# A change to a kernel

A Trainium2 kernel in raw Bass. Each change is traced through the code before it is run; then its result is given, and at the end why.

## The inputs

From the reference program:

~~~python
kernel_name = 'mk_perceiver_d1_seqx_r4_b1bd10'
~~~

The reference program's inputs, by name, type and shape:

~~~text
x: float32 [32, 64, 256]
ctx_1024: float32 [32, 1601, 256]
L0_xattn_ws_w: float32 [256, 4096]
L0_xattn_sa_wq: float32 [256, 256]
L0_xattn_sa_wk: float32 [256, 256]
L0_xattn_sa_wv: float32 [256, 256]
L0_xattn_qa_q: float32 [64, 256]
L0_xattn_qa_wk: float32 [256, 256]
L0_xattn_qa_wv: float32 [256, 256]
L0_xattn_mn_w: float32 [64, 256]
L0_xattn_hn_w: float32 [64, 256]
L0_attn_Wq: float32 [256, 256]
L0_attn_bq: float32 [256]
L0_attn_Wk1: float32 [256, 256]
L0_attn_bk1: float32 [256]
L0_attn_Wk2: float32 [256, 256]
L0_attn_bk2: float32 [256]
L0_attn_Wv1: float32 [256, 256]
L0_attn_bv1: float32 [256]
L0_attn_Wv2: float32 [256, 256]
L0_attn_bv2: float32 [256]
L0_attn_g1: float32 [16]
L0_attn_g2: float32 [16]
L0_attn_g3: float32 [16]
L0_attn_g4: float32 [16]
L0_attn_ln_g: float32 [256]
L0_attn_ln_b: float32 [256]
L0_attn_Wo: float32 [256, 256]
L0_attn_bo: float32 [256]
L0_ffn_router_weight: float32 [8, 256]
L0_ffn_router_bias: float32 [8]
L0_ffn_gate_up_proj: float32 [8, 1024, 256]
L0_ffn_gate_up_proj_bias: float32 [8, 1024]
L0_ffn_down_proj: float32 [8, 256, 512]
L0_ffn_down_proj_bias: float32 [8, 256]
~~~

## The kernel

This version passes the check below. Parts that the changes do not touch are left out, as marked.

~~~python
import concourse.bass as bass
from concourse import mybir
from contextlib import ExitStack
F32 = mybir.dt.float32
F32R = mybir.dt.float32r
ALU = mybir.AluOpType
ACT = mybir.ActivationFunctionType
AX = mybir.AxisListType
P = 128
B, S, D = 32, 64, 256
CTX = 1601
STRIDE, WIN = 8, 16
NWIN = (CTX + STRIDE - (CTX - WIN) % STRIDE - WIN) // STRIDE + 1
BF = STRIDE * D
NROW = 112
NREST = 96
NBLK = NROW + NREST
NT = 202
# ... lines 19 to 21 left out
CT = CF // P
FT = WIN * D // P
DK = D // P
# ... lines 25 to 27 left out
H = 16
HD = D // H
E = 8
ROWS = B * S
LN_EPS = 1e-5
RMS_EPS = 1.1920929e-07
def cross_attention(nc, io, rows, mean, rstd, ident):
    ctx = ExitStack()
    def sb(name, shape, dt=F32):
        return ctx.enter_context(nc.sbuf_tensor(name, shape, dt))
    def pb(name):
        return ctx.enter_context(nc.psum_tensor(name, [P, 512], F32))
    def sem(name):
        return ctx.enter_context(nc.semaphore(name))
    with ctx:
# ... lines 43 to 52 left out
        w_hi = [sb(f"w_hi{i}", [P, 2, CT, 2, S], F32R) for i in range(2)]
        w_lo = [sb(f"w_lo{i}", [P, 2, CT, 2, S], F32R) for i in range(2)]
# ... lines 55 to 71 left out
        stat = sb("stat", [P, 6])
        mv = sb("mv", [P, 2])
        std = sb("std", [P, 4])
        inv = sb("inv", [P, 3])
# ... lines 76 to 105 left out
        turned = sem("turned")
# ... lines 107 to 127 left out
        def _(sp):
# ... lines 129 to 170 left out
        def _(pool):
            tiles = [n_raw[0][NREST:NROW, 1, :, :], n_raw[1][NREST:NROW, 1, :, :], prob[:, :], ident[:, :]]
# ... lines 173 to 183 left out
        def need(eng, name, t, back=0):
            if not (isinstance(t, int) and t < back):
                eng.wait_ge(s[name], t + 1 - back)
        def row(t):
            return rows[:, bass.ds(t, 1), :].rearrange("p o d -> p (o d)")
        def fold_targets(side, i):
            if side == "g":
                j, = i
                at = slice(8 * (j % 2), 8 * (j % 2) + 8)
# ... lines 193 to 204 left out
        def _(act):
# ... lines 206 to 335 left out
        def _(dve):
# ... lines 337 to 342 left out
            def split_t(t, c):
                dve.wait_ge(t_hi_done, CH * t + (c + 1))
                dve.tensor_tensor(t_lo[c % 2][:, :, :], t_raw[c % 2][:, :, :], t_hi[c % 2][:, :, :].bitcast(F32),
                                  ALU.subtract).then_inc(t_lo_done, 1)
            def split_n(t, c, b):
                dve.wait_ge(n_hi_done, 2 * CH * t + (2 * c + b + 1))
                dve.tensor_tensor(n_lo[b][:, :, :], n_raw[c % 2][:, :, b, :], n_hi[b][:, :, :].bitcast(F32),
                                  ALU.subtract).then_inc(n_lo_done, 1)
            def copy_w(t, c, b):
                dve.wait_ge(w_hi_done, 2 * CH * t + (2 * c + b + 1))
                dve.tensor_tensor(w_lo[c % 2][:, :, :, b, :].rearrange("p h k q -> p k h q"),
                                  ps_v[b][:, :].rearrange("p (k h q) -> p k h q", k=CT, h=2),
                                  w_hi[c % 2][:, :, :, b, :].bitcast(F32).rearrange("p h k q -> p k h q"),
                                  ALU.subtract).then_inc(w_lo_done, 1)
            def softmax(t):
# ... lines 358 to 360 left out
                dve.tensor_tensor(score[0:S, :], ps_s[0:S, 0:NWIN], other[0:S, :], ALU.add).then_inc(added, 1)
                dve.tensor_tensor(score[S:P, :], ps_s[S:P, NT + 1:NT + 1 + NWIN], other[S:P, :],
                                  ALU.add).then_inc(added, 1)
# ... lines 364 to 366 left out
                dve.tensor_scalar(ntop[:, :], top[:, :], -SCALE, None, ALU.mult).then_inc(ntop_done, 1)
            def copy_pt(t):
                dve.wait_ge(exp_done, t + 1)
                dve.reciprocal(rden[:, bass.ds(t, 1)], den[:, :]).then_inc(rden_done, 1)
                dve.wait_ge(pt_hi_done, t + 1)
                dve.tensor_tensor(pt_lo[:, :, :, :, :].rearrange("p k b h q -> p (k b h q)"),
                                  ps_p[0:NROW, :],
                                  pt_hi[:, :, :, :, :].bitcast(F32).rearrange("p k b h q -> p (k b h q)"),
                                  ALU.subtract).then_inc(pt_lo_done, 1)
            def norm_a(t):
                dve.wait_ge(x_landed, 5 * 16)
                need(dve, "mu", t, back=1)
                dve.bn_stats(stat[:, :], row(t)).then_inc(s["st0"], 1)
                dve.wait_ge(x_landed, 5 * 16)
                need(dve, "st0", t)
                dve.bn_aggr(mv[:, :], stat[:, :]).then_inc(s["mv0"], 1)
            def norm_b(t):
                need(dve, "sd1", t)
                need(dve, "sd0", t)
                dve.reciprocal(inv[:, 0:2], std[:, 0:2]).then_inc(s["iv"], 1)
                need(dve, "iv", t)
                dve.tensor_scalar(hn[:, :], row(t), mv[:, 0:1], inv[:, 1:2], ALU.subtract, ALU.mult).then_inc(s["h"], 1)
# ... lines 389 to 391 left out
                dve.tensor_tensor(hn[:, :], hn[:, :], memw[:, :], ALU.add).then_inc(s["hs"], 1)
            def norm_c(t):
                need(dve, "sd2", t)
                dve.reciprocal(inv[:, 2:3], std[:, 2:3]).then_inc(s["iv2"], 1)
# ... lines 396 to 399 left out
                dve.tensor_tensor(row(t), row(t), memw[:, :], ALU.add).then_inc(s["x1"], 1)
                dve.wait_ge(x_landed, 5 * 16)
                need(dve, "x1", t)
                dve.bn_stats(stat[:, :], row(t)).then_inc(s["st1"], 1)
                dve.wait_ge(x_landed, 5 * 16)
                need(dve, "st1", t)
                dve.bn_aggr(mv[:, :], stat[:, :]).then_inc(s["mv1"], 1)
            def norm_d(t):
                need(dve, "mv1", t)
                dve.tensor_copy(mean[:, bass.ds(t, 1)], mv[:, 0:1]).then_inc(s["mu"], 1)
                need(dve, "sd3", t)
                dve.reciprocal(rstd[:, bass.ds(t, 1)], std[:, 3:4]).then_inc(s["rs"], 1)
# ... lines 412 to 453 left out
        def _(pe):
            pe.wait_ge(qa_landed, 48)
            for m in range(DK):
                for k in range(DK):
                    mm = pe.matmul(ps_a[:, m * S:(m + 1) * S], qa_wk[:, k, m * P:(m + 1) * P], qa_q[:, k, :],
                                   start=k == 0, stop=k == DK - 1)
            mm.then_inc(a1_ready, 1)
            pe.wait_ge(a1_copied, 1)
            for n, j, side, i in fold_banks():
# ... lines 463 to 466 left out
                tiles = range(8) if side == "g" else range(2 * i[1], 2 * i[1] + 2)
                rhs = a1 if side == "g" else qa_wv
                width = S if side == "g" else D
                for o, f in enumerate(tiles):
                    for k in range(DK):
                        mm = pe.matmul(ps_fold[n % 4][:, o * width:(o + 1) * width], ws[:, j % 2, k, f * P:(f + 1) * P],
                                       rhs[:, k, :], start=k == 0, stop=k == DK - 1)
                mm.then_inc(fold_ready, 1)
            def scores(t, c):
# ... lines 476 to 478 left out
                for k in range(CT):
                    ft = c * CT + k
                    prods = hi_lo_products(g_hi, g_lo, t_hi[c % 2], t_lo[c % 2])
                    for i, (a, b) in enumerate(prods):
                        mm = pe.matmul(ps_s[:, 0:2 * NT], a[:, ft, :, :], b[:, k, :],
                                       start=ft == 0 and i == 0, stop=ft == CH * CT - 1 and i == 2)
                mm.then_inc(scores_done, 1)
            def blocks(t, c, b):
# ... lines 487 to 492 left out
                for kt in range(2):
                    for x, y in hi_lo_products(pt_hi, pt_lo, n_hi[b], n_lo[b]):
                        mm = pe.matmul(ps_w[b][:, :], x[:, kt, b, :, :], y[:, kt, :], start=i == 0, stop=i == 5)
                        i += 1
                mm.then_inc(pw_done, 1)
            def turn(t, c, b):
                pe.wait_ge(pw_copied, 2 * CH * t + (2 * c + b + 1))
                if not (isinstance(t, int) and t == 0 and c == 0):
                    pe.wait_ge(w_lo_done, 2 * CH * t + (2 * c + b - 1))
                for ft in range(CT):
                    mm = pe.transpose(ps_v[b][:, ft * P:(ft + 1) * P], pw[b][:, ft * P:(ft + 1) * P], ident[:, :])
                mm.then_inc(turned, 1)
            def values(t, c, h):
# ... lines 506 to 509 left out
                for k in range(CT):
                    ft = h * CH * CT + c * CT + k
                    for i, (x, y) in enumerate(hi_lo_products(w_hi[c % 2], w_lo[c % 2], v_hi, v_lo)):
                        mm = pe.matmul(ps_m[:, 0:D], x[:, h, k, :, :], y[:, ft, :],
                                       start=c == 0 and h == 0 and k == 0 and i == 0,
                                       stop=c == CH - 1 and h == 1 and k == CT - 1 and i == 2)
                if h:
                    mm.then_inc(mem_done, 1)
            def transpose_prob(t):
# ... lines 519 to 521 left out
                for kt in range(2):
                    for h in range(2):
                        mm = pe.transpose(ps_p[0:NROW, :].rearrange("p (k b h q) -> p k b h q", k=2, b=2, h=2)
                                          [:, kt, :, h, :],
                                          prob[:, 1 - h + kt * NROW:1 - h + (kt + 1) * NROW], ident[:, :])
                mm.then_inc(pt_ready, 1)
# ... lines 528 to 532 left out
            def step(t, last):
                first = isinstance(t, int) and t == 0
                for c in range(CH):
# ... lines 536 to 545 left out
                    turn(t, c, 0)
# ... lines 547 to 550 left out
                    turn(t, c, 1)
# ... lines 552 to 559 left out
            with pe.Fori(1, PAIRS - 1) as t:
                step(t, False)
            step(PAIRS - 1, True)
            for h in range(2):
                values(PAIRS - 1, CH - 1, h)
            for i in range(2):
                norm_sum(PAIRS - 1, i)
def latent_attention(nc, io, rows, mean, rstd, ident, xt_hi, xt_lo, logits):
    ctx = ExitStack()
    def sb(name, shape, dt=F32):
        return ctx.enter_context(nc.sbuf_tensor("a_" + name, shape, dt))
    def two(name, shape, dt=F32):
        return [sb(f"{name}{i}", shape, dt) for i in range(2)]
    def pb(name):
        return ctx.enter_context(nc.psum_tensor("a_" + name, [P, 512], F32))
    def sem(name):
# ... lines 576 to 582 stand in the diff
        w_hi = sb("w_hi", [P, DK, 6 * D], F32R)
        w_lo = sb("w_lo", [P, DK, 6 * D], F32R)
        wr_raw = sb("wr_raw", [P, DK, E])
        wr_hi = sb("wr_hi", [P, DK, E], F32R)
        wr_lo = sb("wr_lo", [P, DK, E], F32R)
        NB = 5 * D + E
# ... lines 589 to 595 stand in the diff
        inv = sb("inv", [P, 1])
        fstat = sb("fstat", [P, 6])
# ... lines 598 to 626 stand in the diff
        bo_ready = sem("bo_ready")
# ... lines 628 to 669 stand in the diff
            def then(ins):
                n[0] += 1
# ... lines 672 to 684 stand in the diff
                                    pattern=[[-HD, P // HD], [0, HD]], channel_multiplier=1))
            then(pool.affine_select(out=view, in_=view, compare_op=ALU.is_ge, fill=0.0, base=HD - 1,
                                    pattern=[[HD, P // HD], [0, HD]], channel_multiplier=-1))
            assert n[0] == MADE
            def keep(t, p):
                need(pool, "xr_l", t)
                for src, dst in ((xr_hi, xt_hi), (xr_lo, xt_lo)):
                    pool.tensor_copy(dst[:, :, bass.ds(t * P, P)], src[:, :, :].bitcast(F32)).then_inc(s["xs"], 1)
            with pool.Fori(0, NTILE) as t:
                keep(t, 0)
# ... lines 695 to 761 stand in the diff
            dve.wait_ge(w_high, 1)
            dve.tensor_tensor(w_lo[:, :, :], w_raw[:, :, :], w_hi[:, :, :].bitcast(F32), ALU.subtract)\
               .then_inc(w_ready, 1)
            dve.wait_ge(w_high, 2)
            dve.tensor_tensor(wr_lo[:, :, :], wr_raw[:, :, :], wr_hi[:, :, :].bitcast(F32), ALU.subtract)\
               .then_inc(w_ready, 1)
            dve.wait_ge(w_high, 3)
            dve.tensor_tensor(bias_row[32:33, :], bias_raw[:, :], bias_row[0:1, :].bitcast(F32), ALU.subtract)\
# ... lines 770 to 866 stand in the diff
                for k in range(DK):
                    for a, b in hi_lo_products(*lhs, *rhs):
                        mm = pe.matmul(out, a(k), b(k), start=i == 0, stop=i == n - 1)
                        i += 1
                if bias is not None:
                    mm = pe.matmul(out, ones[:, :], bias, start=False, stop=True)
# ... lines 873 to 956 stand in the diff
TC = 512
NQ = ROWS // TC
NI = I // P
def experts(nc, io, rows, xt_hi, xt_lo, logits, ident, out):
    ctx = ExitStack()
    def sb(name, shape, dt=F32):
        return ctx.enter_context(nc.sbuf_tensor("e_" + name, shape, dt))
    def two(name, shape, dt=F32):
        return [sb(f"{name}{i}", shape, dt) for i in range(2)]
    def pb(name):
        return ctx.enter_context(nc.psum_tensor("e_" + name, [P, 512], F32))
    def sem(name):
        return ctx.enter_context(nc.semaphore("e_" + name))
    NTILE = ROWS // P
    TQ = TC // P
    SHIFTED = 2
    with ctx:
        gu_raw = sb("gu_raw", [P, DK, 2 * I])
        gu_hi = two("gu_hi", [P, DK, 2 * I], F32R)
        gu_lo = two("gu_lo", [P, DK, 2 * I], F32R)
        dn_raw = sb("dn_raw", [P, NI, D])
        dn_hi = two("dn_hi", [P, NI, D], F32R)
        dn_lo = two("dn_lo", [P, NI, D], F32R)
        gub = two("gub", [P, 2 * NI])
        dnb = sb("dnb", [E, D])
        gate = two("gate", [P, TC])
        up = two("up", [P, TC])
        sig = two("sig", [P, TC])
        prod = two("prod", [P, TC])
        a_hi = two("a_hi", [P, NI, TC], F32R)
        a_lo = two("a_lo", [P, NI, TC], F32R)
        beats = sb("beats", [P, NTILE, E])
        rank = sb("rank", [P, NTILE, E])
        best = sb("best", [P, NTILE])
        comb = sb("comb", [P, NTILE, E])
        total = sb("total", [P, NTILE])
        comb_t = two("comb_t", [E, 4 * P])
        ps_g = [pb("ps_g0"), pb("ps_g1")]
        ps_u = [pb("ps_u0"), pb("ps_u1")]
        ps_d = [pb("ps_d0"), pb("ps_d1")]
        ps_c = pb("ps_c")
        ps_b = pb("ps_b")
# ... lines 999 to 1017 left out
        def need(eng, name, t, back=0, per=1, i=None):
            if not (isinstance(t, int) and t < back):
                eng.wait_ge(s[name], per * t + (per if i is None else i + 1) - per * back)
        def schedule(eng, chunk, split=None):
# ... lines 1022 to 1038 left out
        def bias_there(eng, e, p):
            eng.wait_ge(gub_landed[p], 8 * e + (16 - 8 * p))
        @block.sync
        def _(sp):
# ... lines 1043 to 1060 left out
            for q in range(NQ):
                sp.wait_ge(s["y"], TQ * (NQ * (E - 1) + q + 1))
# ... lines 1063 to 1065 left out
        def _(act):
# ... lines 1067 to 1073 left out
            def high(e, q, it):
                need(act, "act", WS * e + NI * q + it)
                if it == 0:
                    need(act, "down", NQ * e + q, back=2, per=2)
                act.activation(a_hi[q % 2][:, it, :], prod[it % 2][:, :], ACT.Copy).then_inc(s["a_hi"], 1)
            def chunk(e, p, q):
# ... lines 1080 to 1082 left out
                for it in range(NI):
# ... lines 1084 to 1090 left out
                    act.activation(sig[v][:, :], gate[v][:, :], ACT.Sigmoid, scale=ALPHA).then_inc(s["sig"], 1)
# ... lines 1092 to 1095 left out
                if start:
                    for g in range(NTILE // 4):
# ... lines 1098 to 1100 left out
                        act.activation(comb_t[g % 2][:, :], ps_c[0:E, :], ACT.Copy).then_inc(ct_copied, 1)
            routed = [False]
# ... lines 1103 to 1111 left out
        def _(dve):
# ... lines 1113 to 1119 left out
            def route():
# ... lines 1121 to 1141 left out
                dve.tensor_tensor(comb[:, :, :], comb[:, :, :], over(total[:, :]), ALU.mult).then_inc(combined, 1)
            def low(e, q, it):
                need(dve, "a_hi", WS * e + (NI * q + it))
                dve.tensor_tensor(a_lo[q % 2][:, it, :], prod[it % 2][:, :], a_hi[q % 2][:, it, :].bitcast(F32),
                                  ALU.subtract).then_inc(s["a_lo"], 1)
            def activate(e, q, it):
# ... lines 1148 to 1156 left out
                dve.tensor_tensor(prod[v][:, :], prod[v][:, :], sig[v][:, :], ALU.mult).then_inc(s["act"], 1)
            def add(e, q, d):
                need(dve, "down", NQ * e + q, per=2, i=d)
                for i in range(2):
                    t = TQ * q + 2 * d + i
                    dve.scalar_tensor_tensor(rows[:, t, :], ps_d[d][:, i * D:(i + 1) * D], comb[:, t, bass.ds(e, 1)],
                                             rows[:, t, :], ALU.mult, ALU.add).then_inc(s["y"], 1)
            def chunk(e, p, q):
# ... lines 1165 to 1188 left out
                if start:
                    for g in range(NTILE // 2):
                        dve.wait_ge(bias_done, g + 1)
                        dve.tensor_tensor(rows[:, 2 * g:2 * g + 2, :], rows[:, 2 * g:2 * g + 2, :],
                                          ps_b[:, :].rearrange("p (t d) -> p t d", d=D), ALU.add).then_inc(biased, 1)
                    dve.wait_ge(biased, NTILE // 2)
                    dve.wait_ge(combined, 1)
            routed = [False]
# ... lines 1197 to 1209 left out
        def _(pe):
            def down(e, p, q, d):
# ... lines 1212 to 1216 left out
                for i in range(2):
                    r = slice((2 * d + i) * P, (2 * d + i + 1) * P)
                    for k in range(NI):
                        for n, (x, y) in enumerate(hi_lo_products(a_hi[q % 2], a_lo[q % 2], dn_hi[p], dn_lo[p])):
                            mm = pe.matmul(ps_d[d][:, i * D:(i + 1) * D], x[:, k, r], y[:, k, :],
                                           start=k == 0 and n == 0, stop=k == NI - 1 and n == 2)
                mm.then_inc(s["down"], 1)
            def chunk(e, p, q):
# ... lines 1225 to 1229 left out
                for it in range(NI):
                    w, v = WS * e + (NI * q + it), it % 2
                    for bank, made, free, o in ((ps_g, "gu_g", "gate", 0), (ps_u, "gu_u", "up", I)):
# ... lines 1233 to 1235 left out
                        for k in range(DK):
                            for x, y in hi_lo_products(gu_hi[p], gu_lo[p], xt_hi, xt_lo):
                                mm = pe.matmul(bank[v][:, :], x[:, k, c], y[:, k, r], start=i == 0, stop=i == 5)
                                i += 1
                        mm.then_inc(s[made], 1)
# ... lines 1241 to 1244 left out
            def biases():
                pe.wait_ge(combined, 1)
                pe.wait_ge(dnb_landed, 16)
                for g in range(NTILE // 4):
                    if g:
                        pe.wait_ge(ct_copied, g)
                    for t in range(4):
                        mm = pe.transpose(ps_c[0:E, t * P:(t + 1) * P], comb[:, 4 * g + t, :], ident[:, :])
                    mm.then_inc(ct_done, 1)
                    pe.wait_ge(ct_copied, g + 1)
                    for h in range(2):
                        if g or h:
                            pe.wait_ge(biased, 2 * g + h)
                        for t in range(2):
                            o = (2 * h + t) * P
                            mm = pe.matmul(ps_b[:, t * D:(t + 1) * D], comb_t[g % 2][:, o:o + P], dnb[:, :],
                                           start=True, stop=True)
                        mm.then_inc(bias_done, 1)
            schedule(pe, chunk)
            for d in range(2):
                down(E - 1, 1, NQ - 1, d)
def program(nc, io, out):
    NTILE = ROWS // P
    with ExitStack() as outer:
        def sb(name, shape, dt=F32):
            return outer.enter_context(nc.sbuf_tensor(name, shape, dt))
        ident = sb("ident", [P, P])
        rows = sb("rows", [P, NTILE, D])
        mean = sb("mean", [P, NTILE])
        rstd = sb("rstd", [P, NTILE])
        cross_attention(nc, io, rows, mean, rstd, ident)
        xt_hi = sb("xt_hi", [P, DK, ROWS], F32R)
        xt_lo = sb("xt_lo", [P, DK, ROWS], F32R)
        logits = sb("logits", [P, NTILE, E])
        latent_attention(nc, io, rows, mean, rstd, ident, xt_hi, xt_lo, logits)
        experts(nc, io, rows, xt_hi, xt_lo, logits, ident, out)
def lay_out(inputs):
    import numpy as np
    a = {k: np.asarray(v) for k, v in inputs.items()}
    xa, la, ff = "L0_xattn_", "L0_attn_", "L0_ffn_"
# ... lines 1285 to 1294 stand in the diff
    io |= {"gu": a[ff + "gate_up_proj"].transpose(0, 2, 1), "dn": a[ff + "down_proj"].transpose(0, 2, 1),
           "gub": a[ff + "gate_up_proj_bias"].reshape(E, 2 * I // P, P).transpose(0, 2, 1),
           "dnb": a[ff + "down_proj_bias"]}
    return {k: np.ascontiguousarray(v) for k, v in io.items()}
def kernel(**inputs):
    import concourse.bacc as bacc
    from concourse.bass_utils import run_bass_kernel_spmd
    arrays = lay_out(inputs)
    nc = bacc.Bacc("TRN2", target_bir_lowering=False, num_devices=1)
    io = {k: nc.dram_tensor(k, v.shape, F32, kind="ExternalInput").ap() for k, v in arrays.items()}
    out = nc.dram_tensor("out", (B, S, D), F32, kind="ExternalOutput").ap()
    program(nc, io, out)
    return run_bass_kernel_spmd(nc, [arrays], core_ids=[0]).results[0]["out"]
~~~

## The check

Each version is built for the chip and then run in the instruction-level simulator with its race detector on. The run must end, and the outputs must be finite and agree with the reference within bounds. A version can fail by a data race, a semaphore race, a deadlock, NaN or inf, wrong values, a read of memory that it has not written, or a refusal by the build. The simulator fills memory that was never written with NaN and refuses most reads of bytes that still belong to an earlier tile. The race detector takes semaphore waits and drains, with what follows from them, as order. Queue order serves between TensorE's matmuls and transposes, except in the row-tile case below; on another engine it does not order a compute instruction's write after an earlier compute instruction's read, whatever the distance. It also counts as data races, when nothing orders them, two engines on one PSUM bank and 32-partition quadrant, reads included; two matmuls from different row tiles of one tiling mode into one bank and quadrant; and two Pool instructions in which different Q7 cores both read or both write the same 16 partitions, the cores being counted from each operand's start partition. A wait on an engine's compute instruction covers its earlier compute instructions. Most reads of SBUF or PSUM bytes last written under another tensor's name are refused, padding included.

## Change 1, to the kernel above

~~~diff
--- before.py
+++ after.py
@@ -576,7 +576,7 @@
         return ctx.enter_context(nc.semaphore("a_" + name))
     with ctx:
         eps = sb("ln_eps", [P, 1])
-        ind = sb("ind", [P, 2], F32R)
+        mean_of = sb("mean_of", [P, P], F32R)
         mask = sb("mask", [P, P])
         ones = sb("ones", [P, P], F32R)
         w_raw = sb("w_raw", [P, DK, 6 * D])
@@ -589,7 +589,8 @@
         bias_raw = sb("bias_raw", [1, NB])
         bias_row = sb("bias_row", [P, NB], F32R)
         cols = sb("cols_sb", [P, 7, DK])
-        BQ, G1, G2, G3, G4, LG, LB = range(7)
+        BQ, G1, G3, G4, G2, LG, LB = range(7)
+        q_bias = sb("q_bias", [P, 3, DK])
         stat = sb("stat", [P, 6])
         mv = sb("mv", [P, 2])
         std = sb("std", [P, 1])
@@ -598,29 +599,27 @@
         fmv = sb("fmv", [P, 2])
         fstd = sb("fstd", [P, 1])
         finv = sb("finv", [P, 1])
-        xn = two("xn", [P, D])
-        xa_hi = two("xa_hi", [P, DK, P], F32R)
-        xa_lo = two("xa_lo", [P, DK, P], F32R)
+        xn = sb("xn", [P, D])
+        xa_hi = sb("xa_hi", [P, DK, P], F32R)
+        xa_lo = sb("xa_lo", [P, DK, P], F32R)
         kv_hi = two("kv_hi", [P, 4, D], F32R)
         kv_lo = two("kv_lo", [P, 4, D], F32R)
-        q1 = two("q1_", [P, 2, DK, S + 2])
-        sm = two("sm", [P, 2, 3, DK, P])
-        av = two("av", [P, 2, DK, 2])
-        c2 = two("c2_", [P, 2, DK])
-        mixed = two("mixed", [P, DK, 2, S])
-        on = two("on", [P, D])
+        qv = two("qv", [P, 3, DK, P])
+        sq = sb("sq", [P, 2, DK * P])
+        mx = sb("mx", [P, 2, 3, DK * P])
+        on = sb("on", [P, D])
         ot_hi = sb("ot_hi", [P, DK, P], F32R)
         ot_lo = sb("ot_lo", [P, DK, P], F32R)
-        xf = two("xf", [P, D])
+        xf = sb("xf", [P, D])
         xr_hi = sb("xr_hi", [P, DK, P], F32R)
         xr_lo = sb("xr_lo", [P, DK, P], F32R)
-        ps_t = pb("ps_t")
+        ps_x = pb("ps_x")
         ps_kv = [pb("ps_kv0"), pb("ps_kv1")]
-        ps_q = pb("ps_q")
+        ps_qw = pb("ps_qw")
         ps_sq = pb("ps_sq")
+        ps_vm = pb("ps_vm")
         ps_o = pb("ps_o")
         ps_d = pb("ps_d")
-        ps_e = pb("ps_e")
         landed = sem("w_landed")
         made = sem("made")
         gained = sem("gained")
@@ -628,42 +627,42 @@
         w_high = sem("w_high")
         w_ready = sem("w_ready")
         s = {n: sem(n) for n in (
-            "xn xt xa_h xa_l kv_done kv_h kv_l q_done qc sq sm s12 vm av o c2 m0 m1 m2 tr st mv sd iv on ot ot_h "
+            "xn xt xa_h xa_l kv0 kv1 kv_h kv_l q_done qc sq sm s12 av o st mv sd iv on ot ot_h "
             "ot_l wo x2 fst fmv fsd fiv xf xft xr_h xr_l xs lg lgc").split()}
         block = ctx.enter_context(nc.Block())
         NTILE = ROWS // P
         def need(eng, name, t, back=0, per=1, i=None):
-            if not (isinstance(t, int) and t < back):
-                eng.wait_ge(s[name], per * t + (per if i is None else i + 1) - per * back)
+            if isinstance(t, int):
+                if t < back:
+                    return
+                t = min(t - back, NTILE - 1) + back
+            eng.wait_ge(s[name], per * t + (per if i is None else i + 1) - per * back)
         def ticks(eng, stages):
-            deepest = max(lag for lag, _ in stages)
-            start = LOOPED
             def tick(n, slot, among):
                 for lag, f in stages:
                     if among(lag):
                         f(n - lag, (slot + lag) % 2)
-            for n in range(start):
+            for n in range(DEEPEST):
                 tick(n, n % 2, lambda lag: n >= lag)
-            with eng.Fori(start // 2, NTILE // 2) as i:
+            with eng.Fori(DEEPEST // 2, NTILE // 2) as i:
                 for j in range(2):
                     tick(2 * i + j, j, lambda lag: True)
-            for n in range(NTILE, NTILE + deepest):
+            for n in range(NTILE, NTILE + DEEPEST):
                 tick(n, n % 2, lambda lag: n - lag < NTILE)
-        LOOPED = 8
-        def o_of(ct, k):
-            return ps_o[:, (3 * ct + k) * (S + 2):(3 * ct + k + 1) * (S + 2)]
+        DEEPEST = 4
         def row(t):
             return rows[:, bass.ds(t, 1), :].rearrange("p o d -> p (o d)")
         @block.sync
         def _(sp):
-            for i, w in enumerate(("k1", "v1", "k2", "v2", "q", "o")):
+            for i, w in enumerate(("k2", "v2", "k1", "v1", "q", "o")):
                 sp.dma_start(w_raw[:, :, i * D:(i + 1) * D], io["W" + w].rearrange("(k p) h -> p k h", p=P))\
                   .then_inc(landed, 16)
             sp.dma_start(bias_raw[:, :], io["bias"]).then_inc(landed, 16)
             sp.dma_start(wr_raw[:, :, :], io["router_w"].rearrange("(k p) e -> p k e", p=P)).then_inc(landed, 16)
             sp.dma_start(cols[:, :, :], io["cols"]).then_inc(landed, 16)
         LANDED = 9 * 16
-        MADE = 11
+        GAINED = 17
+        MADE = 7
         @block.gpsimd
         def _(pool):
             n = [0]
@@ -672,13 +671,9 @@
                 ins.then_inc(made, 1)
                 pool.wait_ge(made, n[0])
             then(pool.memset(eps[:, :], LN_EPS))
-            then(pool.memset(ind[:, :].bitcast(F32), 0.0))
-            then(pool.memset(ind[0:S, 0:1].bitcast(F32), 1.0 / S))
-            then(pool.memset(ind[S:P, 1:2].bitcast(F32), 1.0 / S))
+            then(pool.memset(mean_of[:, :].bitcast(F32), 1.0 / S))
             then(pool.memset(ones[:, :].bitcast(F32), 1.0))
             then(pool.memset(bias_row[:, :].bitcast(F32), 0.0))
-            for i in range(2):
-                then(pool.memset(q1[i][:, :, :, S:S + 2], 1.0))
             then(pool.memset(mask[:, :], 1.0 / S))
             view = mask[:, :].rearrange("p (j i) -> p j i", i=HD)
             then(pool.affine_select(out=view, in_=view, compare_op=ALU.is_ge, fill=0.0, base=0,
@@ -695,67 +690,66 @@
         @block.scalar
         def _(act):
             act.wait_ge(made, MADE)
-            act.wait_ge(gained, 13)
+            act.wait_ge(gained, GAINED)
             act.activation(w_hi[:, :, :], w_raw[:, :, :], ACT.Copy).then_inc(w_high, 1)
             act.activation(wr_hi[:, :, :], wr_raw[:, :, :], ACT.Copy).then_inc(w_high, 1)
             act.activation(bias_row[0:1, :], bias_raw[:, :], ACT.Copy).then_inc(w_high, 1)
             def high(dst, src, name):
                 act.activation(dst, src, ACT.Copy).then_inc(s[name], 1)
+            def routed(t, p):
+                need(act, "xft", t)
+                need(act, "xt", t, back=-3)
+                need(act, "lg", t, back=1)
+                need(act, "xs", t, back=1, per=2)
+                high(xr_hi[:, :, :], ps_x[:, D:].rearrange("p (k r) -> p k r", k=DK), "xr_h")
             def transposed(t, p):
                 need(act, "xt", t)
-                need(act, "q_done", t, back=2)
-                high(xa_hi[p][:, :, :], ps_t[:, 0:D].rearrange("p (k r) -> p k r", k=DK), "xa_h")
-            def projected(t, p):
-                for i in range(2):
-                    need(act, "kv_done", t, per=2, i=i)
-                    if i == 0:
-                        need(act, "vm", t, back=2)
-                    high(kv_hi[p][:, 2 * i:2 * i + 2, :], ps_kv[i][:, :].rearrange("p (j d) -> p j d", d=D), "kv_h")
-                need(act, "q_done", t)
-                need(act, "o", t, back=2, per=2)
-                for ct in range(DK):
-                    act.activation(q1[p][:, :, ct, 0:S], ps_q[:, ct * P:(ct + 1) * P].rearrange("p (b r) -> p b r", b=2),
-                                   ACT.Identity, bias=cols[:, BQ, ct:ct + 1]).then_inc(s["qc"], 1)
-            def mix(t, p):
-                for b in range(2):
-                    need(act, "c2", t, per=2, i=b)
-                    if b == 0:
-                        need(act, "tr", t, back=2)
-                    for ct in range(DK):
-                        act.activation(mixed[p][:, ct, b, :], o_of(ct, 2)[:, 0:S], ACT.Identity,
-                                       scale=cols[:, G4, ct:ct + 1], bias=c2[p][:, b, ct:ct + 1]).then_inc(s["m0"], 1)
+                need(act, "q_done", t, back=1)
+                high(xa_hi[:, :, :], ps_x[:, 0:D].rearrange("p (k r) -> p k r", k=DK), "xa_h")
             def norm_mixed(t, p):
                 need(act, "mv", t)
                 need(act, "iv", t, back=1)
                 act.activation(std[:, :], mv[:, 1:2], ACT.Sqrt, bias=eps[:, :]).then_inc(s["sd"], 1)
+            def projected(i):
+                def f(t, p):
+                    need(act, f"kv{i}", t)
+                    need(act, "sq", t, back=2, per=2)
+                    high(kv_hi[p][:, 2 * i:2 * i + 2, :], ps_kv[i][:, :].rearrange("p (j d) -> p j d", d=D), "kv_h")
+                return f
             def turned(t, p):
                 need(act, "ot", t)
                 need(act, "wo", t, back=1)
                 high(ot_hi[:, :, :], ps_d[:, 0:D].rearrange("p (k r) -> p k r", k=DK), "ot_h")
+            def queries(t, p):
+                need(act, "q_done", t)
+                need(act, "o", t, back=2)
+                for k, g in enumerate((G1, G3, G4)):
+                    for ct in range(DK):
+                        act.activation(qv[p][:, k, ct, :], ps_qw[:, ct * P:(ct + 1) * P], ACT.Identity,
+                                       scale=cols[:, g, ct:ct + 1], bias=q_bias[:, k, ct:ct + 1])\
+                           .then_inc(s["qc"], 1)
             def norm_out(t, p):
                 need(act, "fmv", t)
                 need(act, "fiv", t, back=1)
                 act.activation(fstd[:, :], fmv[:, 1:2], ACT.Sqrt, bias=eps[:, :]).then_inc(s["fsd"], 1)
-            def routed(t, p):
-                need(act, "xft", t)
-                need(act, "lg", t, back=1)
-                need(act, "xs", t, back=1, per=2)
-                high(xr_hi[:, :, :], ps_e[:, 0:D].rearrange("p (k r) -> p k r", k=DK), "xr_h")
-            ticks(act, [(1, transposed), (7, routed), (6, turned), (4, mix), (2, projected), (6, norm_out),
-                        (5, norm_mixed)])
+            ticks(act, [(4, routed), (1, transposed), (3, norm_mixed), (1, projected(0)), (3, turned),
+                        (1, projected(1)), (1, queries), (3, norm_out)])
         @block.vector
         def _(dve):
             def wide(x, shape):
                 return x.to_broadcast(shape)
             dve.wait_ge(landed, LANDED)
-            n = 0
             for j in range(5):
                 for k in range(DK):
                     at = w_raw[:, k, j * D + k * P:j * D + (k + 1) * P]
                     dve.tensor_tensor(at, at, ident[:, :], ALU.add).then_inc(gained, 1)
+            for k, g in enumerate((G1, G3, G4)):
+                dve.tensor_tensor(q_bias[:, k, :], cols[:, g, :], cols[:, BQ, :], ALU.mult).then_inc(gained, 1)
+            dve.wait_ge(gained, 13)
+            dve.tensor_tensor(q_bias[:, 2, :], q_bias[:, 2, :], cols[:, G2, :], ALU.add).then_inc(gained, 1)
             dve.wait_ge(bo_ready, 1)
             bo = bias_raw[0:1, 4 * D:5 * D]
-            dve.tensor_tensor(bo, bo, ps_e[0:1, 0:D], ALU.add).then_inc(gained, 1)
+            dve.tensor_tensor(bo, bo, ps_o[0:1, 0:D], ALU.add).then_inc(gained, 1)
             for k in range(DK):
                 at = w_raw[:, k, 5 * D:6 * D]
                 dve.tensor_scalar(at, at, cols[:, LG, k:k + 1], None, ALU.mult).then_inc(gained, 1)
@@ -770,97 +764,86 @@
                .then_inc(w_ready, 1)
             def low(dst, src, hi, name):
                 dve.tensor_tensor(dst, src, hi.bitcast(F32), ALU.subtract).then_inc(s[name], 1)
-            def norm(t, p):
-                need(dve, "xt", t, back=2)
-                dve.tensor_scalar(xn[p][:, :], row(t), mean[:, bass.ds(t, 1)], rstd[:, bass.ds(t, 1)], ALU.subtract,
-                                  ALU.mult).then_inc(s["xn"], 1)
+            def stats(src, st, out, done_st, done, t):
+                dve.wait_ge(landed, LANDED)
+                dve.bn_stats(st[:, :], src).then_inc(s[done_st], 1)
+                dve.wait_ge(landed, LANDED)
+                need(dve, done_st, t)
+                dve.bn_aggr(out[:, :], st[:, :]).then_inc(s[done], 1)
+            def stats_mixed(t, p):
+                need(dve, "o", t)
+                stats(ps_o[:, 0:D], stat, mv, "st", "mv", t)
+            def routed(t, p):
+                need(dve, "xr_h", t)
+                low(xr_lo[:, :, :], ps_x[:, D:].rearrange("p (k r) -> p k r", k=DK), xr_hi[:, :, :], "xr_l")
             def transposed(t, p):
                 need(dve, "xa_h", t)
-                low(xa_lo[p][:, :, :], ps_t[:, 0:D].rearrange("p (k r) -> p k r", k=DK), xa_hi[p][:, :, :], "xa_l")
-            def projected(t, p):
-                for i in range(2):
-                    need(dve, "kv_h", t, per=2, i=i)
-                    low(kv_lo[p][:, 2 * i:2 * i + 2, :], ps_kv[i][:, :].rearrange("p (j d) -> p j d", d=D),
-                        kv_hi[p][:, 2 * i:2 * i + 2, :], "kv_l")
-            def squares(t, p):
-                need(dve, "o", t, back=2, per=2)
-                for b in range(2):
+                low(xa_lo[:, :, :], ps_x[:, 0:D].rearrange("p (k r) -> p k r", k=DK), xa_hi[:, :, :], "xa_l")
+            def norm_mixed(t, p):
+                need(dve, "sd", t)
+                dve.reciprocal(inv[:, :], std[:, :]).then_inc(s["iv"], 1)
+                need(dve, "iv", t)
+                need(dve, "ot", t, back=1)
+                dve.tensor_scalar(on[:, :], ps_o[:, 0:D], mv[:, 0:1], inv[:, :], ALU.subtract, ALU.mult)\
+                   .then_inc(s["on"], 1)
+            def squares(b):
+                def f(t, p):
                     need(dve, "sq", t, per=2, i=b)
-                    dve.tensor_tensor(sm[p][:, b, 0:2, :, :].rearrange("p w c d -> p (w c) d"),
+                    need(dve, "o", t, back=1)
+                    dve.tensor_tensor(sq[:, :, :].rearrange("p w (c d) -> p (w c) d", d=P),
                                       ps_sq[:, :].rearrange("p (w d) -> p w d", d=P),
                                       wide(mask[:, :].rearrange("p (o d) -> p o d", o=1), [P, 4, P]), ALU.mult)\
                        .then_inc(s["sm"], 1)
                     need(dve, "sm", t, per=2, i=b)
-                    dve.tensor_tensor(sm[p][:, b, 2, :, :], sm[p][:, b, 0, :, :], sm[p][:, b, 1, :, :], ALU.mult)\
-                       .then_inc(s["s12"], 1)
-                need(dve, "vm", t)
-                for w, g in enumerate((G3, G1)):
-                    dve.tensor_tensor(av[p][:, w, :, :],
-                                      ps_q[:, D + 4 * w:D + 4 * w + 4].rearrange("p (c b) -> p c b", b=2),
-                                      wide(cols[:, g, :].rearrange("p (c o) -> p c o", o=1), [P, DK, 2]), ALU.mult)\
-                       .then_inc(s["av"], 1)
-            def mix(t, p):
-                for b in range(2):
-                    need(dve, "o", t, per=2, i=b)
-                    dve.tensor_tensor(c2[p][:, b, :],
-                                      ps_o[:, 0:6 * (S + 2)].rearrange("p (c k r) -> p c k r", c=DK, k=3)[:, :, 2, S],
-                                      cols[:, G2, :], ALU.mult).then_inc(s["c2"], 1)
-                    for k, w, got, done in ((0, 1, "m0", "m1"), (1, 0, "m1", "m2")):
-                        for ct in range(DK):
-                            need(dve, got, t, per=4, i=2 * b + (1 if k == 0 else ct))
-                            dve.scalar_tensor_tensor(mixed[p][:, ct, b, :], o_of(ct, k)[:, 0:S],
-                                                     av[p][:, w, ct, b:b + 1], mixed[p][:, ct, b, :], ALU.mult,
-                                                     ALU.add).then_inc(s[done], 1)
-            def stats(t, src, st, out, done_st, done):
-                dve.bn_stats(st[:, :], src).then_inc(s[done_st], 1)
-                dve.wait_ge(landed, LANDED)
-                need(dve, done_st, t)
-                dve.bn_aggr(out[:, :], st[:, :]).then_inc(s[done], 1)
-            def norm_mixed(t, p):
-                dve.wait_ge(landed, LANDED)
-                need(dve, "tr", t)
-                stats(t, ps_d[:, 0:D], stat, mv, "st", "mv")
-                need(dve, "sd", t)
-                dve.reciprocal(inv[:, :], std[:, :]).then_inc(s["iv"], 1)
-                need(dve, "iv", t)
-                need(dve, "ot", t, back=2)
-                dve.tensor_scalar(on[p][:, :], ps_d[:, 0:D], mv[:, 0:1], inv[:, :], ALU.subtract, ALU.mult)\
-                   .then_inc(s["on"], 1)
+                    dve.tensor_tensor(mx[:, b, 2, :], sq[:, 0, :], sq[:, 1, :], ALU.mult).then_inc(s["s12"], 1)
+                    dve.tensor_tensor(mx[:, b, 0:2, :], ps_vm[:, :].rearrange("p (w d) -> p w d", w=2), sq[:, :, :],
+                                      ALU.mult).then_inc(s["av"], 1)
+                return f
+            def projected(i):
+                def f(t, p):
+                    need(dve, "kv_h", t, per=2, i=i)
+                    low(kv_lo[p][:, 2 * i:2 * i + 2, :], ps_kv[i][:, :].rearrange("p (j d) -> p j d", d=D),
+                        kv_hi[p][:, 2 * i:2 * i + 2, :], "kv_l")
+                return f
+            def logit(t, p):
+                need(dve, "lg", t)
+                need(dve, "ot", t, back=-1)
+                dve.tensor_copy(logits[:, bass.ds(t, 1), :].rearrange("p o e -> p (o e)"), ps_d[:, D:D + E])\
+                   .then_inc(s["lgc"], 1)
             def turned(t, p):
                 need(dve, "ot_h", t)
                 low(ot_lo[:, :, :], ps_d[:, 0:D].rearrange("p (k r) -> p k r", k=DK), ot_hi[:, :, :], "ot_l")
+            def norm(t, p):
+                need(dve, "xt", t, back=1)
+                dve.tensor_scalar(xn[:, :], row(t), mean[:, bass.ds(t, 1)], rstd[:, bass.ds(t, 1)], ALU.subtract,
+                                  ALU.mult).then_inc(s["xn"], 1)
             def norm_out(t, p):
                 need(dve, "wo", t)
-                dve.tensor_tensor(row(t), row(t), ps_e[:, 0:D], ALU.add).then_inc(s["x2"], 1)
+                need(dve, "q_done", t, back=-2)
+                dve.tensor_tensor(row(t), row(t), ps_qw[:, D:], ALU.add).then_inc(s["x2"], 1)
                 dve.wait_ge(landed, LANDED)
                 need(dve, "x2", t)
-                stats(t, row(t), fstat, fmv, "fst", "fmv")
+                stats(row(t), fstat, fmv, "fst", "fmv", t)
                 need(dve, "fsd", t)
                 dve.reciprocal(finv[:, :], fstd[:, :]).then_inc(s["fiv"], 1)
                 need(dve, "fiv", t)
-                need(dve, "xft", t, back=2)
-                dve.tensor_scalar(xf[p][:, :], row(t), fmv[:, 0:1], finv[:, :], ALU.subtract, ALU.mult)\
+                need(dve, "xft", t, back=1)
+                dve.tensor_scalar(xf[:, :], row(t), fmv[:, 0:1], finv[:, :], ALU.subtract, ALU.mult)\
                    .then_inc(s["xf"], 1)
-            def routed(t, p):
-                need(dve, "xr_h", t)
-                low(xr_lo[:, :, :], ps_e[:, 0:D].rearrange("p (k r) -> p k r", k=DK), xr_hi[:, :, :], "xr_l")
-            def logit(t, p):
-                need(dve, "lg", t)
-                dve.tensor_copy(logits[:, bass.ds(t, 1), :].rearrange("p o e -> p (o e)"), ps_e[:, D:D + E])\
-                   .then_inc(s["lgc"], 1)
-            ticks(dve, [(1, transposed), (7, routed), (6, turned), (4, mix), (2, projected), (7, logit), (3, squares),
-                        (6, norm_out), (5, norm_mixed), (0, norm)])
+            ticks(dve, [(3, stats_mixed), (4, routed), (1, transposed), (3, norm_mixed), (2, squares(0)),
+                        (1, projected(0)), (4, logit), (3, turned), (2, squares(1)), (1, projected(1)), (0, norm),
+                        (3, norm_out)])
         @block.tensor
         def _(pe):
             pe.wait_ge(landed, LANDED)
             for k in range(DK):
-                mm = pe.matmul(ps_e[0:1, 0:D], cols[:, LB, k:k + 1], w_raw[:, k, 5 * D:6 * D], start=k == 0,
+                mm = pe.matmul(ps_o[0:1, 0:D], cols[:, LB, k:k + 1], w_raw[:, k, 5 * D:6 * D], start=k == 0,
                                stop=k == DK - 1)
             mm.then_inc(bo_ready, 1)
             pe.wait_ge(w_ready, 3)
             def turn(bank, src, name):
                 for k in range(DK):
-                    mm = pe.transpose(bank[:, k * P:(k + 1) * P], src(k), ident[:, :])
+                    mm = pe.transpose(bank[:, k * P:(k + 1) * P], src[:, k * P:(k + 1) * P], ident[:, :])
                 mm.then_inc(s[name], 1)
             def product(out, lhs, rhs, bias=None):
                 i, n = 0, 3 * DK + (bias is not None)
@@ -873,84 +856,85 @@
                 return mm
             def tiles(x):
                 return lambda k: x[:, k, :]
+            xa = (tiles(xa_hi), tiles(xa_lo))
+            def weights(at):
+                return [lambda k, w=w: w[:, k, at] for w in (w_hi, w_lo)]
+            def routed(t, p):
+                need(pe, "xf", t)
+                need(pe, "xr_l", t, back=1)
+                need(pe, "xa_l", t, back=-2)
+                turn(ps_x[:, D:], xf, "xft")
             def transposed(t, p):
                 need(pe, "xn", t)
+                need(pe, "xr_l", t, back=4)
                 need(pe, "xa_l", t, back=1)
-                turn(ps_t, lambda k: xn[p][:, k * P:(k + 1) * P], "xt")
-            def projected(t, p):
-                need(pe, "xa_l", t)
-                need(pe, "kv_l", t, back=1, per=2)
-                x = (tiles(xa_hi[p]), tiles(xa_lo[p]))
-                for i in range(2):
-                    at = slice(2 * i * D, 2 * (i + 1) * D)
-                    product(ps_kv[i][:, :], x, [lambda k, w=w: w[:, k, at] for w in (w_hi, w_lo)],
-                            bias_row[:, at]).then_inc(s["kv_done"], 1)
-                need(pe, "qc", t, back=1, per=2)
-                need(pe, "av", t, back=2, per=2)
-                for ct in range(DK):
-                    at = slice(4 * D + ct * P, 4 * D + (ct + 1) * P)
-                    mm = product(ps_q[:, ct * P:(ct + 1) * P], [lambda k, w=w: w[:, k, at] for w in (w_hi, w_lo)], x)
-                mm.then_inc(s["q_done"], 1)
-            def squares(t, p):
-                need(pe, "kv_l", t, per=2)
-                for b in range(2):
+                turn(ps_x[:, 0:D], xn, "xt")
+            def squares(b):
+                def f(t, p):
+                    need(pe, "kv_l", t, per=2)
                     if b:
-                        need(pe, "sm", t, per=2, i=0)
+                        need(pe, "av", t, per=2, i=0)
                     else:
-                        need(pe, "sm", t, back=1, per=2)
+                        need(pe, "av", t, back=1, per=2)
                     r = slice(b * S, (b + 1) * S)
                     for j in range(2):
                         for ct in range(DK):
                             c = slice(ct * P, (ct + 1) * P)
+                            o = (2 * j + ct) * P
                             for i, (x, y) in enumerate(hi_lo_products(kv_hi[p], kv_lo[p], kv_hi[p], kv_lo[p])):
-                                o = (2 * j + ct) * P
-                                mm = pe.matmul(ps_sq[:, o:o + P], x[r, 2 * j, c], y[r, 2 * j + 1, c], start=i == 0,
-                                               stop=i == 2)
+                                mm = pe.matmul(ps_sq[:, o:o + P], x[r, 2 - 2 * j, c], y[r, 3 - 2 * j, c],
+                                               start=i == 0, stop=i == 2)
+                    for i, x in enumerate((kv_hi[p], kv_lo[p])):
+                        mm = pe.matmul(ps_vm[:, :], mean_of[r, :],
+                                       x[r, :, :].rearrange("r (w o) d -> r w o d", o=2)[:, :, 1, :],
+                                       start=i == 0, stop=i == 1)
                     mm.then_inc(s["sq"], 1)
-                need(pe, "qc", min(t + 1, NTILE - 1) if isinstance(t, int) else t + 1, per=2)
-                for w in range(2):
-                    for ct in range(DK):
-                        o = D + 4 * w + 2 * ct
-                        for i, x in enumerate((kv_hi[p], kv_lo[p])):
-                            mm = pe.matmul(ps_q[:, o:o + 2], x[:, 2 * w + 1, ct * P:(ct + 1) * P], ind[:, :],
-                                           start=i == 0, stop=i == 1)
-                mm.then_inc(s["vm"], 1)
-            def mix(t, p):
-                need(pe, "s12", t, per=2)
-                need(pe, "qc", t, per=2)
-                for b in range(2):
-                    if b:
-                        need(pe, "m2", t, per=4, i=1)
-                    else:
-                        need(pe, "m2", t, back=1, per=4)
-                    for ct in range(DK):
-                        for k in range(3):
-                            mm = pe.matmul(o_of(ct, k), sm[p][:, b, k, ct, :], q1[p][:, b, ct, :], start=True,
-                                           stop=True)
-                    mm.then_inc(s["o"], 1)
-            def norm_mixed(t, p):
-                need(pe, "m2", t, per=4)
-                need(pe, "ot_l", t, back=1)
-                turn(ps_d, lambda k: mixed[p][:, k, :, :].rearrange("p b r -> p (b r)"), "tr")
+                return f
+            def projected(i):
+                def f(t, p):
+                    need(pe, "xa_l", t)
+                    need(pe, "kv_l", t, back=1, per=2, i=i)
+                    at = slice(2 * i * D, 2 * (i + 1) * D)
+                    product(ps_kv[i][:, :], xa, weights(at), bias_row[:, at]).then_inc(s[f"kv{i}"], 1)
+                return f
+            def logit(t, p):
+                need(pe, "xr_l", t)
+                need(pe, "lgc", t, back=1)
+                need(pe, "ot_l", t)
+                product(ps_d[:, D:D + E], (tiles(xr_hi), tiles(xr_lo)), (tiles(wr_hi), tiles(wr_lo)),
+                        bias_row[:, 5 * D:]).then_inc(s["lg"], 1)
             def turned(t, p):
                 need(pe, "on", t)
-                turn(ps_d, lambda k: on[p][:, k * P:(k + 1) * P], "ot")
+                need(pe, "ot_l", t, back=1)
+                need(pe, "lgc", t, back=2)
+                turn(ps_d[:, 0:D], on, "ot")
             def output(t, p):
                 need(pe, "ot_l", t)
-                need(pe, "lgc", t, back=1)
-                at = slice(5 * D, 6 * D)
-                product(ps_e[:, 0:D], (tiles(ot_hi), tiles(ot_lo)),
-                        [lambda k, w=w: w[:, k, at] for w in (w_hi, w_lo)],
+                need(pe, "x2", t, back=1)
+                need(pe, "qc", t, back=-1, per=6)
+                product(ps_qw[:, D:], (tiles(ot_hi), tiles(ot_lo)), weights(slice(5 * D, 6 * D)),
                         bias_row[:, 4 * D:5 * D]).then_inc(s["wo"], 1)
-            def routed(t, p):
-                need(pe, "xf", t)
-                turn(ps_e, lambda k: xf[p][:, k * P:(k + 1) * P], "xft")
-            def logit(t, p):
-                need(pe, "xr_l", t)
-                product(ps_e[:, D:D + E], (tiles(xr_hi), tiles(xr_lo)), (tiles(wr_hi), tiles(wr_lo)),
-                        bias_row[:, 5 * D:]).then_inc(s["lg"], 1)
-            ticks(pe, [(1, transposed), (7, routed), (6, turned), (4, mix), (2, projected), (7, logit), (6, output),
-                       (3, squares), (5, norm_mixed)])
+            def queries(t, p):
+                need(pe, "qc", t, back=1, per=6)
+                need(pe, "x2", t, back=3)
+                for ct in range(DK):
+                    mm = product(ps_qw[:, ct * P:(ct + 1) * P], weights(slice(4 * D + ct * P, 4 * D + (ct + 1) * P)),
+                                 xa)
+                mm.then_inc(s["q_done"], 1)
+            def mix(t, p):
+                need(pe, "av", t, per=2)
+                need(pe, "qc", t, per=6)
+                need(pe, "on", t, back=1)
+                for b in range(2):
+                    r = slice(b * S, (b + 1) * S)
+                    for ct in range(DK):
+                        c = slice(ct * P, (ct + 1) * P)
+                        for k in range(3):
+                            mm = pe.matmul(ps_o[r, c], qv[p][:, k, ct, r], mx[:, b, k, c], start=k == 0,
+                                           stop=k == 2)
+                mm.then_inc(s["o"], 1)
+            ticks(pe, [(4, routed), (1, transposed), (2, squares(0)), (1, projected(0)), (4, logit), (3, turned),
+                       (2, squares(1)), (1, projected(1)), (3, output), (1, queries), (2, mix)])
 I = 512
 TOP = 4
 ALPHA, LIMIT = 1.702, 7.0
@@ -1285,10 +1269,10 @@
     ctx = np.zeros((B, NBLK, BF), np.float32)
     ctx.reshape(B, NBLK * STRIDE, D)[:, :CTX] = a["ctx_1024"]
     t = ctx[:, :NT].reshape(PAIRS, 2, NT, CH, CT, P).transpose(0, 3, 5, 4, 1, 2).reshape(PAIRS, CH, P, CT, 2 * NT)
-    col = [a[la + "bq"]] + [np.repeat(a[la + f"g{i}"], HD) for i in range(1, 5)] + [a[la + "ln_g"], a[la + "ln_b"]]
+    col = [a[la + "bq"]] + [np.repeat(a[la + f"g{i}"], HD) for i in (1, 3, 4, 2)] + [a[la + "ln_g"], a[la + "ln_b"]]
     io = {"x": a["x"], "ctxN": ctx, "ctxT": t, "qa_qT": a[xa + "qa_q"].T, "qa_wk": a[xa + "qa_wk"],
           "qa_wvT": a[xa + "qa_wv"].T, "ws_w": a[xa + "ws_w"], "mn_w": a[xa + "mn_w"], "hn_w": a[xa + "hn_w"],
-          "bias": np.concatenate([a[la + n] for n in ("bk1", "bv1", "bk2", "bv2", "bo")]
+          "bias": np.concatenate([a[la + n] for n in ("bk2", "bv2", "bk1", "bv1", "bo")]
                                  + [a[ff + "router_bias"]])[None],
           "cols": np.stack(col).reshape(7, DK, P).transpose(2, 0, 1), "router_w": a[ff + "router_weight"].T}
     io |= {"W" + n: a[la + "W" + n].T for n in ("q", "k1", "v1", "k2", "v2", "o")}
~~~

### Trace

1. The hunks, in the diff's order.
 - Allocations: `ind` becomes `mean_of [P, P]`. `xn`, `xa_*`, `on` and `xf` become single buffers. `qv`, `sq`, `mx` and `q_bias` are new.
 - PSUM: banks become `ps_x`, `ps_kv0/1`, `ps_qw`, `ps_sq`, `ps_vm`, `ps_o`, `ps_d`.
 - Semaphores: `kv0` and `kv1` replace `kv_done`. `vm`, `c2`, `m0..m2` and `tr` go.
 - `need` clamps integer tiles and takes a negative `back`. `ticks` prefills four ticks. `GAINED` is 17 and `MADE` is 7.
 - Pool: fewer memsets.
 - ACT: `queries` writes `qv`; stage lags change.
 - DVE: `q_bias`, `squares(b)` and `stats_mixed`; `logit` now reads `ps_d`.
 - PE: `squares(b)` also fills `ps_vm`, `mix` accumulates in `ps_o`, `output` writes `ps_qw[:, D:]`.
 - Host: the bias order follows the new weight order, and `cols` the new order of BQ, G1, G3, G4, G2.

2. Allocation. Eight banks are named (1+2+1+1+1+1+1), the 8 banks of 2 KiB that the Trainium skill gives. In SBUF the doubled `sm`, `mixed`, `xa_*`, `q1`, `xn`, `on` and `xf` go, while `qv` (6 KiB over two), `sq` (2 KiB) and `mx` (6 KiB) come. Growth is not the concern.

3. Setup counts. Pool's `then` runs for eps, mean_of, ones, bias_row, mask and two selects: 7, equal to `MADE`. On DVE, `gained` rises by 10 for the identities, by 3 for `q_bias` (13, which `dve.wait_ge(gained, 13)` awaits before rewriting row 2), then to 14, 15 for bo, and 17 for the two LG scalings. ACT waits for 17. The bo matmul writes `ps_o[0:1, 0:D]`; DVE reads it after `bo_ready`, and PE's later stages stand behind `pe.wait_ge(w_ready, 3)`. These agree.

4. Weight order. Weights and biases both run k2, v2, k1, v1. `squares` reads `x[r, 2 - 2 * j, c]`: j=0 takes k1, v1 and j=1 takes k2, v2. `ps_vm` gathers index 1 then 3, so v2 then v1. Hence `mx[:, b, 0]` is v2 mean times s1, `mx[:, b, 1]` is v1 mean times s2, and `mx[:, b, 2]` is s1 times s2. They pair with G1, G3 and G4. The old code paired `o_of(ct, 0)` (s1) with `av` w=1 (G1 on projection index 3, the old v2), and s2 with G3 on v1. The algebra matches, with the old `c2` term (G2 times the column sum of s12) carried by `q_bias` row 2, since the old term multiplies s12 by ones.

5. Operands of the new matmuls. `mean_of[r, :]` and `x[r, ...]` both start at partition 0 or 64. `qv[p][:, k, ct, r]` is 128x64 against `mx` 128x128, giving `ps_o[r, c]`, 64x128. Each accumulation group closes before the next starts in the same bank, so clearing the written-bits loses nothing. Two row tiles write `ps_sq` and `ps_vm`: b=1 waits `need(pe, "av", t, per=2, i=0)`, which follows DVE reads that follow `sq`. That orders them.

6. Reuse of single buffers. `sq` for b=1 is overwritten after `sq` i=1, which PE raises after `av` i=0, so the earlier DVE read is complete. `mv` and `inv` of tile t come after `o` of t, and PE's `mix` waited `on` of t-1. `finv` and `fmv` of t follow `wo` of t; PE's `routed` of t-1, earlier in that tick, waited `xf`. Each is closed by a semaphore path.

7. Deadlock, with a middle tick n=8. PE runs routed(4), transposed(7), squares(0)(6), projected(0)(7), logit(4), turned(5), and on to mix(6). ACT routed(4) waits xt through 7, which PE raises second after reading `xn` from tick 7. DVE logit(4) awaits `ot` through 5; PE turned(5) needs on(5), issued earlier on DVE, and lgc only through 3. DVE norm_out(5) awaits q_done through 7; PE queries(7) needs x2 through 4. At the tail the clamp holds targets at NTILE-1. The first loop tick is 4 and includes lag 4 with tile 0. No cycle appears.

8. Shared bank `ps_d`: do two engines touch it together? At tick 8 PE writes `ps_d[:, D:D + E]` for tile 4 (`lg`=5), then `ps_d[:, 0:D]` for tile 5 (`ot`=6). DVE `logit` waits `need(dve, "lg", t)` (5) and `need(dve, "ot", t, back=-1)` (4+1+1=6), then copies from `ps_d[:, D:D + E]`. ACT `turned` waits `need(act, "ot", t)` (6) and `need(act, "wo", t, back=1)` (5), then reads `ps_d[:, 0:D]`. Both reads are released by the same `ot`=6.
 - Does ACT learn of `lgc` of tile 4 by another path? wo(4) comes from PE's tick 7, before `lg`(4). `kv0`(7) is raised before PE's logit. PE's `turned` waits lgc at 5+1-2=4, tiles 0 to 3 only. Nothing carries lgc=5 to ACT.
 - Does DVE wait for ACT? `ot_h` is awaited in DVE `turned`, after `logit`. So no edge exists either way.
 The two reads cover all 128 partitions of one bank. The Trainium skill's PSUM page says ScalarE and VectorE reading one bank and quadrant together collide even at disjoint columns, and the check counts reads.

9. Is `ps_x` alike? ACT `routed` raises `xr_h`, which frees DVE to read `ps_x[:, D:]`. ACT's next instruction, `transposed`, waits `xt` (already met) and `q_done` of t-1, then reads `ps_x[:, 0:D]`. It does not wait for `xr_l` of that tile. PE transposed(7) waits xr_l at 7+1-4=4, tiles 0 to 3. This pair is also unordered, from tick 4 on.

10. `ps_qw`: DVE `norm_out` reads `ps_qw[:, D:]` after `wo` and `q_done` of t+2; ACT `queries` reads `ps_qw[:, 0:D]` after that same `q_done`. ACT does not wait for `x2`, and DVE does not wait for that tile's `qc`. A third unordered pair. The waits with negative `back` keep PE's writes off readers, but not one reader off the other.

11. Weighing. Arithmetic, counts, WAR reuse and progress hold. Three banks each admit ACT and DVE reads with no semaphore between them, repeated nearly every tick. `ps_x` is the tightest, since `xr_h` releases DVE just as ACT goes on to its next read of the bank. The forecast is a PSUM bank conflict reported as a data race, first met around tick 3 or 4; what remains in doubt is only whether the detector flags such a pair of reads on these schedules.

Verdict before the run: it fails with a data race (chance of passing: 15 in 100).

### Result

The version failed with a data race.

~~~text
PsumBankConflict: PSUM bank conflict (core 0): Activation READ(a_ps_qw) and the earlier DVE READ(a_ps_qw) both use PSUM bank 3, partitions 0-31, and nothing orders them: the earlier instruction is DVE instruction #696 and engine Activation is only synchronized with DVE instructions through #690.
Prior Instruction I-2631 : DVE TensorTensor wait:S[a_q_done]>=3 out=[dt.float32@rows_set:[[4096, 128], [1, 256]]] in=[dt.float32@rows_set:[[4096, 128], [1, 256]], dt.float32@a_ps_qw_set+256:[[512, 128], [1, 256]]] op=AluOpType.add  update:S[a_x2]++1
Current Instruction I-2377 : ACT Activation wait:S[a_o]>=1 out=[dt.float32@a_qv0_set:[[768, 128], [1, 128]]] in=[dt.float32@a_ps_qw_set:[[512, 128], [1, 128]], dt.float32@a_q_bias_set:[[6, 128], [1, 1]], dt.float32@a_cols_sb_set+2:[[14, 128], [1, 1]], 0] func=ActivationFunctionType.Identity  update:S[a_qc]++1
~~~

## Trying a fix

Step 10 found it: DVE `norm_out` (tile 0, `S[a_q_done]>=3`) and ACT `queries` (`S[a_o]>=1`) both read `a_ps_qw`, and Activation is synchronized with DVE only through #690, not #696. Steps 8 and 9 name the same slip in `ps_d` and `ps_x`; all three need reader-to-reader waits.

~~~diff
--- before.py
+++ after.py
@@ -706,4 +706,5 @@
                 need(act, "xt", t)
                 need(act, "q_done", t, back=1)
+                need(act, "xr_l", t, back=3)
                 high(xa_hi[:, :, :], ps_x[:, 0:D].rearrange("p (k r) -> p k r", k=DK), "xa_h")
             def norm_mixed(t, p):
@@ -808,5 +809,5 @@
             def logit(t, p):
                 need(dve, "lg", t)
-                need(dve, "ot", t, back=-1)
+                need(dve, "ot_h", t, back=-1)
                 dve.tensor_copy(logits[:, bass.ds(t, 1), :].rearrange("p o e -> p (o e)"), ps_d[:, D:D + E])\
                    .then_inc(s["lgc"], 1)
@@ -820,5 +821,5 @@
             def norm_out(t, p):
                 need(dve, "wo", t)
-                need(dve, "q_done", t, back=-2)
+                need(dve, "qc", t, back=-2, per=6)
                 dve.tensor_tensor(row(t), row(t), ps_qw[:, D:], ALU.add).then_inc(s["x2"], 1)
                 dve.wait_ge(landed, LANDED)
~~~

DVE `norm_out` now follows all six `qc` of tile t+2, DVE `logit` follows `ot_h` of t+1, and ACT `transposed` follows `xr_l` of t-3. Each awaited instruction comes earlier in its engine's tick, needing nothing behind the new wait, so no cycle is expected. `qc` and `ot_h` imply the replaced waits. `need` clamps the tail. The remaining risk is an error in values or another race hidden so far. Chance of passing: 85 in 100.

The patched version passed the check.

The run confirms that the three waits together pass the check; it was simulated, not run on a chip. The patch cures the reported fault. The `xr_l` and `ot_h` hunks, which no run tested alone, order the like pairs on the other two banks. What is given up is overlap: DVE `norm_out` now follows all six `queries` activations. An ACT wait for `x2` of tile t-2 in `queries` would be another place to order this pair.

## Why change 1 failed

The rule is in the check's text: two engines on one PSUM bank and quadrant conflict, reads included, unless something orders them. In the original kernel the two results lay in separate banks, `ps_e` and `ps_q`, so these reads could overlap safely.

On a chip the fault bites when the two reads overlap in time. The Trainium skill's PSUM page measures ScalarE and VectorE reads of one bank and quadrant, disjoint columns included, as `PSUM_COLLISION` with mostly wrong data.

The trace in hindsight. The forecast was right, and step 10 decided it by naming the pair that was reported. Steps 8 and 9 describe further unordered pairs of the same kind. The patched version changes or adds a wait for each; no run reported those two.

Step 11 singles out `ps_x` as "the tightest", which the run does not show: `routed` and `logit` have lag 4, so the `ps_x` and `ps_d` pairs begin at tick 4, while the `ps_qw` pair exists at tick 3 and was reported. Its doubt "whether the detector flags such a pair" is settled by the message.

To carry over. When a change packs results that ACT and DVE read into one PSUM bank and 32-partition quadrant, look for a semaphore path from one reader's completion to the other. A common producer's increment that releases both readers orders neither against the other.
